# A change to a kernel

A Trainium2 kernel in Tile. Each change is traced through the code before it is run; then its result is given, and at the end why.

## The inputs

From the reference program:

~~~python
kernel_name = 'mk_gps_d1_gnn_r8_096f5d'
~~~

The reference program's inputs, by name, type and shape:

~~~text
x: float32 [1250, 512]
src: int32 [40000]
dst: int32 [40000]
L0_gnn_gate_W: float32 [512, 4]
L0_gnn_gate_b: float32 [4]
L0_gnn_Wl: float32 [4, 2, 512, 512]
L0_gnn_bl: float32 [4, 2, 512]
L0_gnn_Wr: float32 [4, 2, 512, 512]
L0_mix_ln1_g: float32 [2, 512]
L0_mix_ln1_b: float32 [2, 512]
L0_mix_ln2_g: float32 [2, 512]
L0_mix_ln2_b: float32 [2, 512]
L0_mix_Wq: float32 [2, 512, 512]
L0_mix_bq: float32 [2, 512]
L0_mix_Wk: float32 [2, 512, 512]
L0_mix_bk: float32 [2, 512]
L0_mix_Wv: float32 [2, 512, 512]
L0_mix_bv: float32 [2, 512]
L0_mix_Wo: float32 [2, 512, 512]
L0_mix_bo: float32 [2, 512]
L0_mix_proj: float32 [2, 256, 64]
L0_mix_W1: float32 [2, 512, 2048]
L0_mix_b1: float32 [2, 2048]
L0_mix_W2: float32 [2, 2048, 512]
L0_mix_b2: float32 [2, 512]
~~~

## The kernel

This version passes the check below. Parts that the changes do not touch are left out, as marked.

~~~python
from contextlib import ExitStack
import concourse.bass as bass
import concourse.tile as tile
from concourse import mybir
from concourse.masks import make_identity
F32 = mybir.dt.float32
FR = mybir.dt.float32r
F16 = mybir.dt.float16
I32 = mybir.dt.int32
AF = mybir.ActivationFunctionType
ALU = mybir.AluOpType
AX = mybir.AxisListType
N, D, E = 1250, 512, 40000
TP, NT = 128, 10
NP = NT * TP
KB = 4
H, DH, NBF = 8, 64, 256
NEXP = 4
CH = ((0, 3), (3, 3), (6, 4))
QG = ((0, 2), (2, 1), (3, 2), (5, 1), (6, 2), (8, 2))
NORM = 64.0 ** -0.25
EPS_K = 1e-4
EPS_LN = 1e-5
ROUND = 12582912.0
W = 32
ET = (E + 127) // 128
AW = N + W
def edge_groups(margin=6):
    groups, t = [], 0
    while t < ET:
        e = t + 1
        while e < ET and N * (((e + 1) / ET) ** 2 - (t / ET) ** 2) + margin <= W:
            e += 1
        groups.append((t, e))
        t = e
    return groups
GROUPS = edge_groups()
NG = len(GROUPS)
def f32(ap):
    return ap.bitcast(F32)
def weave(*streams):
    order = sorted((k / n, j) for j, (_, n) in enumerate(streams) for k in range(n))
    for _, j in order:
        next(streams[j][0], None)
    for g, _ in streams:
        for _ in g:
            pass
def rows(t):
    return min(TP, N - t * TP)
def width(c):
    return min(CH[c][1] * TP, N - CH[c][0] * TP)
class Net:
    def __init__(self, tc, io):
        self.tc, self.nc, self.io = tc, tc.nc, io
        self.adds = []
        self.ctx = ExitStack()
        nc = self.nc
        self.const = self.pool("const", 1)
        self.small = self.pool("small", 2)
        self.dram = self.pool("scratch", 1, bass.MemoryType.DRAM)
        self.ps = self.pool("ps", 2, bass.MemoryType.PSUM)
        self.ident = self.const.tile([128, 128], F32, name="ident")
        make_identity(nc, self.ident)
        self.ones_col = self.const.tile([128, 128], F32, name="ones_col")
        nc.gpsimd.memset(self.ones_col, 1.0)
        self.ones_r = self.const.tile([128, 256], FR, name="ones_r")
        nc.gpsimd.memset(self.ones_r.bitcast(F32), 1.0)
        self.epsk = self.const.tile([128, 1], F32, name="epsk")
        nc.gpsimd.memset(self.epsk, EPS_K)
        self.blk = self.const.tile([128, 2], FR, name="blk")
        nc.gpsimd.memset(self.blk.bitcast(F32), 0.0)
        for r in range(2):
            nc.gpsimd.memset(self.blk[r * 64 : r * 64 + 64, r : r + 1].bitcast(F32), 1.0)
    def pool(self, name, bufs, space=None, ctx=None, side=None):
        kw = {} if space is None else {"space": space}
        if space != bass.MemoryType.DRAM:
            kw["reuse_waits"] = "tile"
        return (ctx or self.ctx).enter_context(self.tc.tile_pool(name=name, bufs=bufs, side=side, **kw))
    def psum(self, tag, bufs):
        return self.ps.tile([128, 512], F32, name=tag, tag=tag, bufs=bufs)
    def load_vectors(self):
        nc, io = self.nc, self.io
        row = 0
        self.vcol = {}
        with self.tc.tile_pool(name="vec", bufs=1) as vp:
            raw = vp.tile([128, 128], F32, name="vraw")
# ... lines 87 to 96 left out
            self.vecs = self.const.tile([128, 128], F32, name="vecs")
            nc.vector.tensor_copy(self.vecs, pt[:, :128])
    def vec(self, name, i, m):
        c = self.vcol[name, i] + m
        return self.vecs[:, c : c + 1]
    def bcast(self, pool, ap, name):
        t = pool.tile([128, D], F32, name=name)
        self.nc.gpsimd.dma_start(t, ap.partition_broadcast(128))
        return t
    def split_w(self, pool, src, shape, name, bufs, stage=None, eng=None):
        nc = self.nc
        f = pool.tile(shape, F32, name=name + "f", tag=name + "f", bufs=stage or bufs)
        (eng or nc.sync).dma_start(f, src)
        hi = pool.tile(shape, FR, name=name + "h", tag=name + "h", bufs=bufs)
        lo = pool.tile(shape, FR, name=name + "l", tag=name + "l", bufs=bufs)
        nc.scalar.copy(hi, f)
        nc.gpsimd.tensor_sub(lo, f, f32(hi))
        return hi, lo
    def mm3(self, out, pairs):
        nc = self.nc
        n = len(pairs)
        for i, ((lh, ll), (rh, rl)) in enumerate(pairs):
            nc.tensor.matmul(out, lh, rh, start=i == 0, stop=False)
            nc.tensor.matmul(out, lh, rl, start=False, stop=False)
            nc.tensor.matmul(out, ll, rh, start=False, stop=i == n - 1)
    def ln_stats(self, xs, p=TP):
        nc, nt = self.nc, len(xs)
        small = lambda nm, *s: self.small.tile([TP, 4, *s], F32, name=nm)[:p, :nt]
        mv = small("mv", 2)
        for j, x in enumerate(xs):
            st = self.small.tile([TP, 6], F32, name="bst")[:p]
# ... lines 128 to 139 left out
    def normalize(self, out, x, rstd, nb, j):
        self.nc.vector.tensor_scalar(
            out, x, rstd[:, j : j + 1], nb[:, j : j + 1], op0=ALU.mult, op1=ALU.add
        )
    def transpose_split(self, zs, hi, lo, gb=None, work=None):
        nc = self.nc
        w = len(zs) * TP
        for kb in range(KB):
            pt = self.psum("tr", 2)
            for j, z in enumerate(zs):
                nc.tensor.transpose(
                    pt[:, j * TP : (j + 1) * TP], z[:, kb * 128 : (kb + 1) * 128], self.ident[:TP, :TP]
                )
            if gb is None:
                nc.scalar.copy(hi[:, kb, :w], pt[:, :w])
                nc.vector.tensor_sub(lo[:, kb, :w], pt[:, :w], f32(hi[:, kb, :w]))
            else:
                g, b, i = gb
                full = work("tfull")
                nc.scalar.activation(
                    full[:, :w], pt[:, :w], AF.Identity, bias=self.vec(b, i, kb), scale=self.vec(g, i, kb)
                )
                nc.vector.tensor_copy(hi[:, kb, :w], full[:, :w])
                nc.vector.tensor_sub(lo[:, kb, :w], full[:, :w], f32(hi[:, kb, :w]))
    def chunk_tile(self, c):
        return [self.yp.tile([128, KB, CH[c][1] * TP], FR, name="yc", tag=f"yc{c}", bufs=2) for _ in range(2)]
    def norm_transposed(self, xs, c, gb, work):
        rstd, nb = self.ln_stats(xs)
        zs = []
        for j, x in enumerate(xs):
            z = work("z")
            self.normalize(z, x, rstd, nb, j)
            zs.append(z)
        hi, lo = self.chunk_tile(c)
        self.transpose_split(zs, hi, lo, gb, work)
        return hi, lo
    def mix(self, layers=2, before=None, side=None):
        nc, io = self.nc, self.io
        self.xm_d = [self.dram.tile([NT, TP, D], F32, name=f"xm_d{i}") for i in range(3)]
        self.xt_d = [self.dram.tile([2, 128, KB, width(c)], F32, name=f"xt_d{c}") for c in range(3)]
        with ExitStack() as cx:
            self.yp = self.pool("y", 1, ctx=cx)
            self.op = self.pool("o", 1, ctx=cx)
            y = [None] * 3
            with ExitStack() as c1:
                self.work = self.pool("front", 1, ctx=c1)
                for c, (t0, n) in enumerate(CH):
                    xs, zs = [], []
                    for t in range(t0, t0 + n):
                        x = self.work.tile([TP, D], F32, name="x0", tag="x0", bufs=5)
                        if rows(t) < TP:
                            nc.gpsimd.memset(x[96:TP], 0.0)
                        nc.sync.dma_start(x[: rows(t)], io["x"][t * TP : t * TP + rows(t), :])
                        xs.append(x)
                    rstd, nb = self.ln_stats(xs)
                    for j, t in enumerate(range(t0, t0 + n)):
                        z = self.work.tile([TP, D], F32, name="xn", tag="xn", bufs=5)
                        self.normalize(z, xs[j], rstd, nb, j)
                        nc.scalar.dma_start(self.xm_d[0][t], z)
                        zs.append(z)
                    hi = self.work.tile([128, KB, 512], FR, name="xth", tag="xth", bufs=1)
                    lo = self.work.tile([128, KB, 512], FR, name="xtl", tag="xtl", bufs=1)
                    self.transpose_split(zs, hi, lo)
                    self.gates(c, hi, lo, self.work)
                    nc.scalar.dma_start(self.xt_d[c][0], f32(hi[:, :, : width(c)]))
                    nc.scalar.dma_start(self.xt_d[c][1], f32(lo[:, :, : width(c)]))
                    y[c] = self.norm_transposed(zs, c, ("ln1_g", "ln1_b", 0), lambda nm: self.work.tile([128, 512], F32, name=nm, tag="wt", bufs=8))
            for i in range(layers):
                with ExitStack() as c2:
                    x1, y2 = self.attention(i, y, self.pool("att", 1, ctx=c2))
                if before is not None and i == layers - 1:
                    before()
                with ExitStack() as c2:
                    y = self.mlp(i, x1, y2, self.pool("mlp", 1, ctx=c2), i == layers - 1, side)
    def attention(self, i, y, ap):
        nc, io = self.nc, self.io
        def yk(kb, c):
            w = CH[c][1] * TP
            return y[c][0][:, kb, :w], y[c][1][:, kb, :w]
        def yt(kb, t):
            c = 0 if t < 3 else 1 if t < 6 else 2
            o = (t - CH[c][0]) * TP
            return y[c][0][:, kb, o : o + TP], y[c][1][:, kb, o : o + TP]
        def f32t(nm, shape=(128, 512)):
            return ap.tile(list(shape), F32, name=nm, tag="f", bufs=8)
        def frt(nm):
            return ap.tile([128, 512], FR, name=nm, tag="r", bufs=10)
        PH = ap.tile([128, NBF], FR, name="PH")
        PL = ap.tile([128, NBF], FR, name="PL")
        pr = ap.tile([128, 2, DH], F32, name="praw")
        nc.scalar.dma_start(pr, io["proj"][i].rearrange("(b p) d -> p b d", p=128))
        pt = self.psum("tr", 2)
# ... lines 232 to 236 left out
        vt = ap.tile([TP, NT, H, 66], F32, name="vt")
        nc.gpsimd.memset(vt[:, :, :, 64:65], 1.0)
        nc.gpsimd.memset(vt[:, :, :, 65:66], 0.0)
        sv = ap.tile([66, H], F32, name="sv")
        def values():
            bv = f32t("bv")
            nc.gpsimd.dma_start(bv, io["bv"][i].partition_broadcast(128))
            W = []
            for kb in range(KB):
                f, hi, lo = f32t("wvf"), frt("wvh"), frt("wvl")
                nc.sync.dma_start(f, io["Wv"][i][kb * 128 : (kb + 1) * 128, :])
                nc.scalar.copy(hi, f)
                nc.gpsimd.tensor_sub(lo, f, f32(hi))
                W.append((hi, lo))
            yield
            for t in range(NT):
                pv = self.psum("mm", 3)
                self.mm3(pv[:TP, :], [(yt(kb, t), W[kb]) for kb in range(KB)])
                nc.vector.tensor_tensor(
                    vt[:, t, :, 0:64],
# ... lines 257 to 259 left out
                )
                yield
            acc = ap.tile([TP, H * 66], F32, name="vacc", tag="stk", bufs=7)
            v2 = vt.rearrange("p t h d -> p t (h d)")
            nc.gpsimd.tensor_add(acc, v2[:, 0], v2[:, 1])
            for t in range(2, NT):
                nc.gpsimd.tensor_add(acc[: rows(t)], acc[: rows(t)], v2[: rows(t), t])
            yield
            pv = self.psum("mm", 3)
            for h in range(H):
# ... lines 270 to 274 left out
        on = [self.op.tile([TP, n, D], F32, name="on", tag=f"on{c}", bufs=1) for c, (_, n) in enumerate(CH)]
        T, dg, cx = {}, {}, {}
        def project(nm, m):
            WH, WL = self.split_w(
                ap, io["W" + nm][i][:, m * 128 : (m + 1) * 128].rearrange("(kb p) f -> p kb f", p=128),
                [128, KB, 128], "wp", 2, 1,
            )
            bias = self.vec("b" + nm, i, m)
            for r in range(2):
                T[nm, 2 * m + r] = ap.tile([128, NP], FR, name="stk", tag="stk", bufs=7)
            d = ap.tile([TP, NT, 2], F32, name="dg", tag="dg" + nm, bufs=2)
            dg[nm, 2 * m], dg[nm, 2 * m + 1] = d[:, :, 0], d[:, :, 1]
            yield
            for c, (t0, n) in enumerate(CH):
                wd, s = n * TP, t0 * TP
                pq = self.psum("mm", 3)
                self.mm3(pq[:, :wd], [((WH[:, kb, :], WL[:, kb, :]), yk(kb, c)) for kb in range(KB)])
                full = f32t("qfull")
                nc.scalar.activation(full[:, :wd], pq[:, :wd], AF.Identity, bias=bias)
                for r in range(2):
                    S = T[nm, 2 * m + r]
                    rs, ro = slice(r * 64, r * 64 + 64), slice(64 - r * 64, 128 - r * 64)
                    nc.vector.tensor_copy(S[rs, s : s + wd], full[rs, :wd])
                    nc.gpsimd.tensor_sub(S[ro, s : s + wd], full[rs, :wd], f32(S[rs, s : s + wd]))
                sq = f32t("sq")
                nc.scalar.activation(sq[:, :wd], full[:, :wd], AF.Square)
                sqh, sql = frt("sqh"), frt("sql")
                nc.scalar.copy(sqh[:, :wd], sq[:, :wd])
                nc.gpsimd.tensor_sub(sql[:, :wd], sq[:, :wd], f32(sqh[:, :wd]))
                yield
                pd = self.psum("mm", 3)
                nc.tensor.matmul(pd[0:2, :wd], self.blk, sqh[:, :wd], start=True, stop=False)
                nc.tensor.matmul(pd[0:2, :wd], self.blk, sql[:, :wd], start=False, stop=True)
                dT = ap.tile([2, 512], F32, name="dT", tag="dT", bufs=1)
                nc.scalar.mul(dT[:, :wd], pd[0:2, :wd], 0.5 * NORM * NORM)
                pt = self.psum("tr", 2)
                for j in range(n):
                    nc.tensor.transpose(pt[:TP, j * 2 : j * 2 + 2], dT[:, j * TP : (j + 1) * TP], self.ident[:2, :2])
                nc.vector.tensor_copy(
                    d[:, t0 : t0 + n, :], pt[:TP, : n * 2].rearrange("p (t f) -> p t f", f=2)
                )
                yield
        def dash(S, t0, n):
            ps = self.psum("ds", 3)
            for j in range(n):
                t = t0 + j
                o = ps[:TP, j * NBF : (j + 1) * NBF]
                nc.tensor.matmul(o, S[:, t * TP : (t + 1) * TP], PH, start=True, stop=False)
                nc.tensor.matmul(o, S[:, t * TP : (t + 1) * TP], PL, start=False, stop=True)
            return ps
        def keys(h):
            S = T["k", h]
            nm = ap.tile([TP, 6], F32, name="nm", tag="nm", bufs=2)
            es = []
            for g in range(5):
                ps = dash(S, 2 * g, 2)
                mx = ap.tile([TP, 2], F32, name="mx", tag="mx", bufs=3)
# ... lines 332 to 347 left out
                eh = ap.tile([TP, 2, NBF], FR, name="eh", tag="eh", bufs=5)
                el = ap.tile([TP, 2, NBF], FR, name="el", tag="el", bufs=5)
# ... lines 350 to 353 left out
            m1 = ap.tile([TP, 1], F32, name="m1", tag="m1", bufs=2)
# ... lines 355 to 359 left out
            m2 = ap.tile([1, 1], F32, name="m2", tag="m2", bufs=2)
# ... lines 361 to 364 left out
            nmx = ap.tile([TP, 1], F32, name="nmx", tag="nmx", bufs=2)
            nc.vector.tensor_copy(nmx, pb[:TP, 0:1])
            u = ap.tile([TP, NT], F32, name="u", tag="u", bufs=2)
# ... lines 368 to 373 left out
            cf = ap.tile([TP, NT], F32, name="cf", tag="cf", bufs=2)
            nc.scalar.activation(cf, u, AF.Exp, bias=nmx, scale=-1.0)
            ch = ap.tile([TP, NT, 66], FR, name="cvh", tag="cvh", bufs=1)
            cl = ap.tile([TP, NT, 66], FR, name="cvl", tag="cvl", bufs=1)
            for a, b in ((0, 5), (5, 10)):
                cv = ap.tile([TP, 5, 66], F32, name="cv", tag="cv", bufs=1)
# ... lines 380 to 383 left out
                nc.vector.tensor_sub(cl[:, a:b], cv, f32(ch[:, a:b]))
            yield
            pc = self.psum("mm", 3)
            o = pc[:66, :NBF]
            for t in range(NT):
                k = slice(0, rows(t))
# ... lines 390 to 393 left out
            cT = ap.tile([66, NBF], F32, name="cT", tag="cT", bufs=1)
# ... lines 395 to 399 left out
            cxh = ap.tile([128, 2, 66], FR, name="cxh", tag="cxh", bufs=2)
            cxl = ap.tile([128, 2, 66], FR, name="cxl", tag="cxl", bufs=2)
# ... lines 402 to 406 left out
        def queries(h, then=None):
            S = T["q", h]
            et, qps, ots = {}, {}, {}
            def features(c):
                t0, n = CH[c]
                for g0, gn in QG:
# ... lines 413 to 415 left out
                    mx = ap.tile([TP, 2], F32, name="mx", tag="mx", bufs=3)
# ... lines 417 to 420 left out
                    nb = ap.tile([TP, 2], F32, name="nbq", tag="nbq", bufs=3)
# ... lines 422 to 448 left out
            def combine(c):
                wd = CH[c][1] * TP
                cxh, cxl = cx[h]
                po = self.psum("mm", 3)
                self.mm3(po[:66, :wd], [((cxh[:, b, :], cxl[:, b, :]), qps[c][b]) for b in range(2)])
                ots[c] = f32t("oT")
                nc.scalar.copy(ots[c][:66, :wd], po[:66, :wd])
            def divide(c):
# ... lines 457 to 463 left out
                rc = ap.tile([TP, 4], F32, name="rc", tag="rc", bufs=2)
# ... lines 465 to 479 left out
        def load_wo():
            WoH = [ap.tile([128, NP], FR, name="woh", tag="stk", bufs=7) for _ in range(2)]
            WoL = [ap.tile([128, NP], FR, name="wol", tag="stk", bufs=7) for _ in range(2)]
            for kb in range(KB):
                cs = slice(kb % 2 * D, kb % 2 * D + D)
                f = f32t("wof")
                nc.sync.dma_start(f, io["Wo"][i][kb * 128 : (kb + 1) * 128, :])
                nc.scalar.copy(WoH[kb // 2][:, cs], f)
                nc.gpsimd.tensor_sub(WoL[kb // 2][:, cs], f, f32(WoH[kb // 2][:, cs]))
                wo.append((WoH[kb // 2][:, cs], WoL[kb // 2][:, cs]))
            self.bo = ap.tile([128, D], F32, name="bo", tag="stk", bufs=7)
            nc.gpsimd.dma_start(self.bo, io["bo"][i].partition_broadcast(128))
        def attn_out(c):
            t0, n = CH[c]
            oh, ol = self.chunk_tile(c)
            self.transpose_split([on[c][:, j, :] for j in range(n)], oh, ol)
            xt = self.op.tile([TP, n, D], F32, name="x1", tag=f"on{c}", bufs=1)
            for j in range(n):
                t = t0 + j
                sl = slice(j * TP, (j + 1) * TP)
                po = self.psum("mm", 3)
                self.mm3(po, [((oh[:, kb, sl], ol[:, kb, sl]), wo[kb]) for kb in range(KB)])
                xb = f32t("xb")
                nc.sync.dma_start(xb, self.xm_d[i][t])
                nc.gpsimd.tensor_add(xb, xb, self.bo)
                x1[t] = xt[:, j, :]
                nc.vector.tensor_add(x1[t], po, xb)
            y2[c] = self.norm_transposed(x1[t0 : t0 + n], c, ("ln2_g", "ln2_b", i), f32t)
        weave((values(), 13), (project("k", 0), 7))
        weave((keys(0), 9), (project("q", 0), 7))
        for h in range(H):
# ... lines 511 to 515 left out
            if h // 2 < 3:
                streams.append((project("kq"[h % 2], h // 2 + 1), 7))
            weave(*streams)
        return x1, y2
    def mlp(self, i, x1, y2, mp, last, side=None):
        nc, io = self.nc, self.io
        def weights(m):
            W1 = self.split_w(
                mp, io["W1"][i][:, m * 128 : (m + 1) * 128].rearrange("(kb p) f -> p kb f", p=128),
                [128, KB, 128], "w1", 2,
            )
            W2 = self.split_w(mp, io["W2"][i][m * 128 : (m + 1) * 128, :], [128, D], "w2", 3, 2)
            return W1, W2
# ... lines 529 to 531 left out
        def work_tile(nm):
            return mp.tile([128, 512], F32, name=nm, tag="wt", bufs=6)
        for c in range(3):
# ... lines 535 to 537 left out
            acc = [self.psum("mm" if j < 2 else "ds", 3) for j in range(n)]
            def hidden(m):
                nonlocal ready
                (W1H, W1L), W2 = ready
                ph = self.psum("ds", 3)
                self.mm3(
                    ph[:, :wd],
                    [((W1H[:, kb, :], W1L[:, kb, :]), (y2h[:, kb, :wd], y2l[:, kb, :wd])) for kb in range(KB)],
                )
                if m < 15 or c < 2:
                    ready = weights((m + 1) % 16)
                full = mp.tile([128, 512], F32, name="hf", tag="hf", bufs=2)
                nc.scalar.activation(full[:, :wd], ph[:, :wd], AF.Gelu, bias=self.vec("b1", i, m))
                hh = mp.tile([128, 512], FR, name="hh", tag="hh", bufs=2)
                hl = mp.tile([128, 512], FR, name="hl", tag="hl", bufs=2)
                nc.vector.tensor_copy(hh[:, :wd], full[:, :wd])
                nc.vector.tensor_sub(hl[:, :wd], full[:, :wd], f32(hh[:, :wd]))
                return hh, hl, *W2
# ... lines 556 to 583 left out
    def prep_edges(self):
        nc, io = self.nc, self.io
        ep = self.const
        self.slo = ep.tile([128, ET], F32, name="slo")
        self.key = ep.tile([128, ET], F32, name="key")
        self.base = ep.tile([1, NG], F32, name="base")
        self.base_i = ep.tile([1, NG], I32, name="base_i")
        self.ctl = ep.tile([1, 2], I32, name="ctl")
        self.io_s = ep.tile([128, TP], F16, name="io_s")
        self.io_k = ep.tile([128, NT, W], F16, name="io_k")
# ... lines 594 to 597 left out
        with self.tc.tile_pool(name="edge", bufs=1) as p:
# ... lines 599 to 601 left out
            for nm in ("src", "dst"):
                raw = p.tile([128, 3, 128], I32, name=nm + "_i")
# ... lines 604 to 612 left out
                f[nm] = p.tile([128, 3, 128], F32, name=nm + "_f")
# ... lines 614 to 616 left out
            shi = p.tile([128, 3, 128], F32, name="shi")
            slo = p.tile([128, 3, 128], F32, name="slo_t")
            mn = p.tile([128, 3], F32, name="mn")
# ... lines 620 to 628 left out
            for x in (slo, shi, f["dst"]):
                pt = self.psum("mm", 3)
# ... lines 631 to 636 left out
            shi_e = p.tile([128, ET], F32, name="shi_e")
            nc.vector.tensor_copy(shi_e, tabs[1][:, :ET])
            dst_e = p.tile([128, ET], F32, name="dst_e")
# ... lines 640 to 644 left out
            row = p.tile([1, ET], F32, name="row")
# ... lines 646 to 650 left out
            pb = self.psum("mm", 3)
            nc.tensor.matmul(pb[:, :ET], self.ones_col[0:1, :], row, start=True, stop=True)
            rel = p.tile([128, ET], F32, name="rel")
            nc.vector.tensor_sub(rel, dst_e, pb[:, :ET])
            nc.vector.scalar_tensor_tensor(self.key, rel, float(NT), shi_e, op0=ALU.mult, op1=ALU.add)
            mx = p.tile([128, 1], F32, name="mx")
# ... lines 657 to 659 left out
            self.span = ep.tile([1, 1], F32, name="span")
            nc.vector.tensor_reduce(self.span, pt[0:1, :128], AX.X, ALU.max)
    def add_group(self, g, A, p, base, psum):
        nc = self.nc
        a, b = GROUPS[g]
        pt = psum()
        for t in range(a, b):
            ks = p.tile([128, TP], F16, name="ks", tag="ks", bufs=4)
            kd = p.tile([128, NT, W], F16, name="kd", tag="kd", bufs=4)
# ... lines 669 to 682 left out
    def decide(self, dmax):
        nc = self.nc
        v = self.small.tile([1, 4], F32, name="dv")
        nc.vector.tensor_reduce(v[:, 0:1], dmax, AX.X, ALU.max)
        nc.vector.tensor_scalar(v[:, 0:1], v[:, 0:1], 2048.0, None, op0=ALU.is_ge)
        nc.vector.tensor_scalar(v[:, 1:2], self.span, float(W), None, op0=ALU.is_ge)
        nc.vector.tensor_tensor(v[:, 2:3], v[:, 0:1], v[:, 1:2], op=ALU.max)
        nc.vector.tensor_scalar(v[:, 3:4], self.span, 1.0 / W, 1.0, op0=ALU.mult, op1=ALU.add)
        nc.vector.tensor_copy(self.ctl, v[:, 2:4])
    def general_A(self, A):
# ... lines 693 to 695 left out
        with self.tc.For_i(0, trips, 1):
            self.adds = []
            with self.tc.tile_pool(name="gen", bufs=1) as p:
# ... lines 699 to 704 left out
    def gates(self, c, hi, lo, p):
        nc, io = self.nc, self.io
        t0, n = CH[c]
        w = n * TP
        if c == 0:
            self.gw = self.const.tile([TP, NT, NEXP], F32, name="gw")
            self.gWH, self.gWL = self.split_w(
                p, io["gate_W"].rearrange("(kb p) f -> p kb f", p=128), [128, KB, NEXP], "gw_", 1, eng=nc.scalar
            )
            self.gb = p.tile([128, NEXP], F32, name="gb")
            nc.gpsimd.dma_start(self.gb, io["gate_b"].partition_broadcast(128))
        pl = self.psum("mm", 3)
        self.mm3(
            pl[:NEXP, :w],
            [((self.gWH[:, kb, :], self.gWL[:, kb, :]), (hi[:, kb, :w], lo[:, kb, :w])) for kb in range(KB)],
        )
        lt = p.tile([NEXP, 512], F32, name="lt", tag="lt", bufs=1)
        nc.scalar.copy(lt[:, :w], pl[:NEXP, :w])
        pt = self.psum("tr", 2)
        for j in range(n):
            nc.tensor.transpose(
                pt[:TP, j * NEXP : (j + 1) * NEXP], lt[:, j * TP : (j + 1) * TP], self.ident[:NEXP, :NEXP]
            )
        small = lambda nm, *s: self.small.tile([TP, 4, *s], F32, name=nm)[:, :n]
        bc = lambda a: a.unsqueeze(2).to_broadcast([TP, n, NEXP])
        g = small("gl", NEXP)
        nc.vector.tensor_tensor(
            g, pt[:TP, : n * NEXP].rearrange("p (t e) -> p t e", e=NEXP),
            self.gb[:TP].unsqueeze(1).to_broadcast([TP, n, NEXP]), op=ALU.add,
        )
        m = small("gm")
        nc.vector.tensor_reduce(m, g, AX.X, ALU.max)
        nc.vector.tensor_tensor(g, g, bc(m), op=ALU.subtract)
        nc.scalar.activation(g, g, AF.Exp)
        s = small("gs")
        nc.vector.tensor_reduce(s, g, AX.X, ALU.add)
        nc.vector.reciprocal(s, s)
        nc.vector.tensor_tensor(g, g, bc(s), op=ALU.mult)
        rank = small("grank", NEXP)
        nc.vector.memset(rank, 0.0)
        for a in range(NEXP):
            for b in range(a + 1, NEXP):
                ge = small("gge")
                nc.vector.tensor_tensor(ge, g[:, :, a], g[:, :, b], op=ALU.is_ge)
                nc.vector.tensor_add(rank[:, :, b], rank[:, :, b], ge)
                nc.vector.tensor_scalar(ge, ge, -1.0, 1.0, op0=ALU.mult, op1=ALU.add)
                nc.vector.tensor_add(rank[:, :, a], rank[:, :, a], ge)
        nc.vector.tensor_scalar(rank, rank, 2.0, None, op0=ALU.is_lt)
        nc.vector.tensor_tensor(self.gw[:, t0 : t0 + n, :], g, rank, op=ALU.mult)
    def aggregate(self, A, slow, p):
        nc, ivn = self.nc, self.ivn
        parts = 2 if slow else 1
        self.ag_d = [self.dram.tile([2, 128, KB, n * TP], F32, name=f"ag_d{c}{slow}") for c, (_, n) in enumerate(CH)]
        self.A_d = self.dram.tile([parts, NT, TP, NT * TP], F32, name=f"A_d{slow}")
        dmax = p.tile([1, 3], F32, name="dmax")
        xh = p.tile([TP, NT, D], FR, name="xnh")
        xl = p.tile([TP, NT, D], FR, name="xnl")
        for t in range(NT):
            f = p.tile([TP, D], F32, name="xnf", tag="xnf", bufs=3)
# ... lines 764 to 766 left out
        for c, (t0, n) in enumerate(CH):
            w = n * TP
            ac = []
            for k in range(parts):
                a = p.tile([TP, 4, NT, TP], FR, name="ac", tag="ac", bufs=parts)
# ... lines 772 to 779 left out
            pd = self.psum("mm", 3)
# ... lines 781 to 787 left out
            inv = p.tile([128, 512], F32, name="inv", tag="inv", bufs=2)[:, :w]
            pos = p.tile([128, 512], F32, name="pos", tag="pos", bufs=1)[:, :w]
# ... lines 790 to 797 left out
            for fb in range(KB):
                pa = self.psum("mm", 3)
# ... lines 800 to 805 left out
                full = p.tile([128, 512], F32, name="agf", tag="agf", bufs=2)[:, :w]
                nc.vector.tensor_mul(full, pa[:, :w], inv)
                hi = p.tile([128, 512], FR, name="agh", tag="agh", bufs=2)[:, :w]
                lo = p.tile([128, 512], FR, name="agl", tag="agl", bufs=2)[:, :w]
# ... lines 810 to 815 left out
    def layers(self, slow, p):
        nc, io, ivn = self.nc, self.io, self.ivn
        parts = 2 if slow else 1
        acc = []
        def residuals():
            for t in range(NT):
                a = p.tile([TP, D], F32, name="acc", tag="acc", bufs=NT)
                nc.scalar.dma_start(a, self.xm_d[2][t])
                b = p.tile([TP, D], F32, name="accx", tag="r", bufs=2)
                r_ = rows(t)
                nc.scalar.dma_start(b[:r_], io["x"][t * TP : t * TP + r_, :])
                nc.gpsimd.tensor_add(a[:r_], a[:r_], b[:r_])
                acc.append(a)
            self.final_consts(p)
        def weight(src):
            return [self.split_w(p, src[kb * 128 : (kb + 1) * 128, :], [128, D], "w", 10, 3) for kb in range(KB)]
        def first(e):
            wl, wr = weight(io["Wl"][e, 0]), weight(io["Wr"][e, 0])
            hs = []
            for c in range(3):
                w = width(c)
                act = []
                for d in (self.ag_d[c], self.xt_d[c]):
                    pr = []
                    for k in range(2):
                        us = []
                        for kb in range(KB):
                            a = p.tile([128, D], FR, name="sact", tag="sz", bufs=27)
                            nc.sync.dma_start(f32(a[:, :w]), d[k][:, kb, :w])
                            us.append(a)
                        pr.append(us)
                    act.append(pr)
                hi = p.tile([128, KB, w], FR, name=f"hh{c}")
                lo = p.tile([128, KB, w], FR, name=f"hl{c}")
                for m in range(KB):
                    ms = slice(m * 128, (m + 1) * 128)
                    ph = self.psum("mm", 3)
                    self.mm3(
                        ph[:, :w],
                        [
                            ((wt[kb][0][:, ms], wt[kb][1][:, ms]), (ac[0][kb][:, :w], ac[1][kb][:, :w]))
                            for wt, ac in ((wl, act[0]), (wr, act[1]))
                            for kb in range(KB)
                        ],
                    )
                    full = p.tile([128, 512], F32, name="hfull", tag="hfull", bufs=2)
                    nc.scalar.activation(full[:, :w], ph[:, :w], AF.Relu, bias=self.vec("bl", e, m))
                    nc.vector.tensor_copy(hi[:, m, :w], full[:, :w])
                    nc.vector.tensor_sub(lo[:, m, :w], full[:, :w], f32(hi[:, m, :w]))
                hs.append((hi, lo))
            return hs
        def ht(hs, kb, t):
            c = 0 if t < 3 else 1 if t < 6 else 2
            o = (t - CH[c][0]) * TP
            return hs[c][0][:, kb, o : o + rows(t)], hs[c][1][:, kb, o : o + rows(t)]
        def second(e, hs):
            wl, wr = weight(io["Wl"][e, 1]), weight(io["Wr"][e, 1])
            bl = p.tile([128, D], F32, name="bl1", tag="bl1", bufs=1)
# ... lines 874 to 877 left out
            for t in range(NT):
# ... lines 879 to 881 left out
                zh = p.tile([128, D], FR, name="zh", tag="sz", bufs=27)[:r_]
                zl = p.tile([128, D], FR, name="zl", tag="sz", bufs=27)[:r_]
# ... lines 884 to 886 left out
            for dt in range(NT):
                at = []
                for k in range(parts):
                    a = p.tile([TP, NT, TP], FR, name="at", tag=f"at{k}", bufs=3 - parts)
# ... lines 891 to 893 left out
                pr = self.psum("mm", 3)
                self.mm3(pr[:m_, :], [(ht(hs, kb, dt), wr[kb]) for kb in range(KB)])
                u = p.tile([TP, D], F32, name="u", tag="u", bufs=2)[:m_]
# ... lines 897 to 906 left out
                r = p.tile([TP, D], F32, name="r", tag="r", bufs=2)[:m_]
# ... lines 908 to 913 left out
    def final_consts(self, p):
        nc = self.nc
        self.jm = p.tile([TP, 3, 16], F32, name="jm")
        nc.gpsimd.iota(self.jm, pattern=[[0, 3], [1, 16]], base=-16, channel_multiplier=0,
                       allow_small_or_imprecise_dtypes=True)
        self.j16 = p.tile([TP, 2, 16], F32, name="j16")
        nc.gpsimd.iota(self.j16, pattern=[[0, 2], [1, 16]], base=0, channel_multiplier=0,
                       allow_small_or_imprecise_dtypes=True)
    def final(self, x1, p, out):
# ... lines 923 to 925 left out
        z = p.tile([TP, D], F32, name="z", tag="zf", bufs=2)[:n]
        self.normalize(z, x1, rstd, nb, 0)
        small = lambda nm, *s, dt=F32: self.small.tile([TP, *s], dt, name=nm)[:n]
# ... lines 929 to 951 left out
        fl = small("ffl", 3)
# ... lines 953 to 971 left out
    def run(self):
        tc, nc = self.tc, self.nc
        with self.ctx:
            self.load_vectors()
            ax = ExitStack()
            def before():
                self.A16 = self.pool("A16", 1, ctx=ax, side="right").tile([TP, NT, AW], F16, name="A16")
                nc.gpsimd.memset(self.A16, 0.0)
                self.prep_edges()
            def side(step, p):
                for g in range(NG * step // 48, NG * (step + 1) // 48):
                    self.add_group(g, self.A16, p, self.base_i, lambda: self.psum("tr", 2))
            self.mix(before=before, side=side)
            self.ivn = self.const.tile([TP, NT], F32, name="ivn")
# ... lines 986 to 991 left out
            with tc.If(flag > 0):
                with ExitStack() as cx:
                    A32 = self.pool("A32", 1, ctx=cx).tile([TP, NT, AW], F32, name="A32")
# ... lines 995 to 998 left out
_INS = [
# ... lines 1000 to 1004 left out
def kernel(**inputs):
# ... lines 1006 to 1009 left out
    arrays, io = {}, {}
    for name in _INS:
# ... lines 1012 to 1014 left out
        io[short] = nc.dram_tensor("in_" + name, a.shape, mybir.dt.from_np(a.dtype), kind="ExternalInput").ap()
    io["out"] = nc.dram_tensor("out", (N, D), F32, kind="ExternalOutput").ap()
# ... lines 1017 to 1021 left out
~~~

## The check

Each version is built for the chip and then run in the instruction-level simulator with its race detector on. The run must end, and the outputs must be finite and agree with the reference within bounds. A version can fail by a data race, a semaphore race, a deadlock, NaN or inf, wrong values, a read of memory that it has not written, or a refusal by the build. The simulator fills memory that was never written with NaN and refuses most reads of bytes that still belong to an earlier tile. Tile gives a tile its slot at its first write; tiles of one tag take their slots in the order in which the code first writes them, while other ready work may be reordered; a deadlock over slots is found when the kernel is built.

## Change 1, to the kernel above

~~~diff
--- before.py
+++ after.py
@@ -17,6 +17,7 @@
 H, DH, NBF = 8, 64, 256
 NEXP = 4
 CH = ((0, 3), (3, 3), (6, 4))
+PIECES = tuple((s, min(256, N - s)) for s in range(0, N, 256))
 QG = ((0, 2), (2, 1), (3, 2), (5, 1), (6, 2), (8, 2))
 NORM = 64.0 ** -0.25
 EPS_K = 1e-4
@@ -49,6 +50,11 @@
     return min(TP, N - t * TP)
 def width(c):
     return min(CH[c][1] * TP, N - CH[c][0] * TP)
+def take(g, n):
+    for _ in range(n):
+        next(g, None)
+        yield
+FILL = (6, 4)
 class Net:
     def __init__(self, tc, io):
         self.tc, self.nc, self.io = tc, tc.nc, io
@@ -61,10 +67,9 @@
         self.ps = self.pool("ps", 2, bass.MemoryType.PSUM)
         self.ident = self.const.tile([128, 128], F32, name="ident")
         make_identity(nc, self.ident)
-        self.ones_col = self.const.tile([128, 128], F32, name="ones_col")
+        self.ones_r = self.const.tile([128, 128], FR, name="ones_r")
+        self.ones_col = f32(self.ones_r)
         nc.gpsimd.memset(self.ones_col, 1.0)
-        self.ones_r = self.const.tile([128, 256], FR, name="ones_r")
-        nc.gpsimd.memset(self.ones_r.bitcast(F32), 1.0)
         self.epsk = self.const.tile([128, 1], F32, name="epsk")
         nc.gpsimd.memset(self.epsk, EPS_K)
         self.blk = self.const.tile([128, 2], FR, name="blk")
@@ -176,7 +181,10 @@
     def mix(self, layers=2, before=None, side=None):
         nc, io = self.nc, self.io
         self.xm_d = [self.dram.tile([NT, TP, D], F32, name=f"xm_d{i}") for i in range(3)]
-        self.xt_d = [self.dram.tile([2, 128, KB, width(c)], F32, name=f"xt_d{c}") for c in range(3)]
+        self.xt_d = self.dram.tile([2, 128, KB, NP], F32, name="xt_d")
+        self.xr_d = self.dram.tile([NEXP, KB, 128, NP], F32, name="xr_d")
+        fx = ExitStack()
+        self.fill = self.own_terms(self.pool("fill", 1, ctx=fx, side="right"))
         with ExitStack() as cx:
             self.yp = self.pool("y", 1, ctx=cx)
             self.op = self.pool("o", 1, ctx=cx)
@@ -201,16 +209,42 @@
                     lo = self.work.tile([128, KB, 512], FR, name="xtl", tag="xtl", bufs=1)
                     self.transpose_split(zs, hi, lo)
                     self.gates(c, hi, lo, self.work)
-                    nc.scalar.dma_start(self.xt_d[c][0], f32(hi[:, :, : width(c)]))
-                    nc.scalar.dma_start(self.xt_d[c][1], f32(lo[:, :, : width(c)]))
+                    cols = slice(t0 * TP, t0 * TP + n * TP)
+                    nc.scalar.dma_start(self.xt_d[0][:, :, cols], f32(hi[:, :, : n * TP]))
+                    nc.scalar.dma_start(self.xt_d[1][:, :, cols], f32(lo[:, :, : n * TP]))
                     y[c] = self.norm_transposed(zs, c, ("ln1_g", "ln1_b", 0), lambda nm: self.work.tile([128, 512], F32, name=nm, tag="wt", bufs=8))
             for i in range(layers):
                 with ExitStack() as c2:
                     x1, y2 = self.attention(i, y, self.pool("att", 1, ctx=c2))
-                if before is not None and i == layers - 1:
-                    before()
+                if i == layers - 1:
+                    for _ in self.fill:
+                        pass
+                    fx.close()
+                    if before is not None:
+                        before()
                 with ExitStack() as c2:
                     y = self.mlp(i, x1, y2, self.pool("mlp", 1, ctx=c2), i == layers - 1, side)
+    def own_terms(self, p):
+        nc, io = self.nc, self.io
+        for s, w in PIECES:
+            xt = [p.tile([128, KB, 256], FR, name="fx", tag=f"fx{k}", bufs=1) for k in range(2)]
+            for k in range(2):
+                nc.sync.dma_start(f32(xt[k][:, :, :w]), self.xt_d[k][:, :, s : s + w])
+            for e in range(NEXP):
+                for m in range(KB):
+                    WH, WL = self.split_w(
+                        p, io["Wr"][e, 0][:, m * 128 : (m + 1) * 128].rearrange("(kb p) f -> p kb f", p=128),
+                        [128, KB, 128], "fw", 2, 1,
+                    )
+                    ps = self.psum("fl", 1)
+                    self.mm3(
+                        ps[:, :w],
+                        [((WH[:, kb, :], WL[:, kb, :]), (xt[0][:, kb, :w], xt[1][:, kb, :w])) for kb in range(KB)],
+                    )
+                    o = p.tile([128, 256], F32, name="fo", tag="fo", bufs=2)
+                    nc.scalar.copy(o[:, :w], ps[:, :w])
+                    nc.scalar.dma_start(self.xr_d[e, m][:, s : s + w], o[:, :w])
+                    yield
     def attention(self, i, y, ap):
         nc, io = self.nc, self.io
         def yk(kb, c):
@@ -221,9 +255,9 @@
             o = (t - CH[c][0]) * TP
             return y[c][0][:, kb, o : o + TP], y[c][1][:, kb, o : o + TP]
         def f32t(nm, shape=(128, 512)):
-            return ap.tile(list(shape), F32, name=nm, tag="f", bufs=8)
-        def frt(nm):
-            return ap.tile([128, 512], FR, name=nm, tag="r", bufs=10)
+            return ap.tile(list(shape), F32, name=nm, tag="f", bufs=7)
+        def frt(nm, shape=(128, 512)):
+            return ap.tile(list(shape), FR, name=nm, tag="r", bufs=11)
         PH = ap.tile([128, NBF], FR, name="PH")
         PL = ap.tile([128, NBF], FR, name="PL")
         pr = ap.tile([128, 2, DH], F32, name="praw")
@@ -250,7 +284,7 @@
                 W.append((hi, lo))
             yield
             for t in range(NT):
-                pv = self.psum("mm", 3)
+                pv = self.psum("mm", 2)
                 self.mm3(pv[:TP, :], [(yt(kb, t), W[kb]) for kb in range(KB)])
                 nc.vector.tensor_tensor(
                     vt[:, t, :, 0:64],
@@ -259,13 +293,13 @@
                     op=ALU.add,
                 )
                 yield
-            acc = ap.tile([TP, H * 66], F32, name="vacc", tag="stk", bufs=7)
+            acc = ap.tile([TP, H * 66], F32, name="vacc", tag="stk", bufs=6)
             v2 = vt.rearrange("p t h d -> p t (h d)")
             nc.gpsimd.tensor_add(acc, v2[:, 0], v2[:, 1])
             for t in range(2, NT):
                 nc.gpsimd.tensor_add(acc[: rows(t)], acc[: rows(t)], v2[: rows(t), t])
             yield
-            pv = self.psum("mm", 3)
+            pv = self.psum("mm", 2)
             for h in range(H):
                 nc.tensor.matmul(
                     pv[:66, h : h + 1], acc[:, h * 66 : (h + 1) * 66], self.ones_col[:, 0:1], start=True, stop=True
@@ -275,19 +309,21 @@
         on = [self.op.tile([TP, n, D], F32, name="on", tag=f"on{c}", bufs=1) for c, (_, n) in enumerate(CH)]
         T, dg, cx = {}, {}, {}
         def project(nm, m):
-            WH, WL = self.split_w(
-                ap, io["W" + nm][i][:, m * 128 : (m + 1) * 128].rearrange("(kb p) f -> p kb f", p=128),
-                [128, KB, 128], "wp", 2, 1,
+            wf, WH, WL = f32t("wf", (128, KB, 128)), frt("wh", (128, KB, 128)), frt("wl", (128, KB, 128))
+            nc.sync.dma_start(
+                wf, io["W" + nm][i][:, m * 128 : (m + 1) * 128].rearrange("(kb p) f -> p kb f", p=128)
             )
+            nc.scalar.copy(WH, wf)
+            nc.gpsimd.tensor_sub(WL, wf, f32(WH))
             bias = self.vec("b" + nm, i, m)
             for r in range(2):
-                T[nm, 2 * m + r] = ap.tile([128, NP], FR, name="stk", tag="stk", bufs=7)
+                T[nm, 2 * m + r] = ap.tile([128, NP], FR, name="stk", tag="stk", bufs=6)
             d = ap.tile([TP, NT, 2], F32, name="dg", tag="dg" + nm, bufs=2)
             dg[nm, 2 * m], dg[nm, 2 * m + 1] = d[:, :, 0], d[:, :, 1]
             yield
             for c, (t0, n) in enumerate(CH):
                 wd, s = n * TP, t0 * TP
-                pq = self.psum("mm", 3)
+                pq = self.psum("mm", 2)
                 self.mm3(pq[:, :wd], [((WH[:, kb, :], WL[:, kb, :]), yk(kb, c)) for kb in range(KB)])
                 full = f32t("qfull")
                 nc.scalar.activation(full[:, :wd], pq[:, :wd], AF.Identity, bias=bias)
@@ -302,10 +338,10 @@
                 nc.scalar.copy(sqh[:, :wd], sq[:, :wd])
                 nc.gpsimd.tensor_sub(sql[:, :wd], sq[:, :wd], f32(sqh[:, :wd]))
                 yield
-                pd = self.psum("mm", 3)
+                pd = self.psum("mm", 2)
                 nc.tensor.matmul(pd[0:2, :wd], self.blk, sqh[:, :wd], start=True, stop=False)
                 nc.tensor.matmul(pd[0:2, :wd], self.blk, sql[:, :wd], start=False, stop=True)
-                dT = ap.tile([2, 512], F32, name="dT", tag="dT", bufs=1)
+                dT = f32t("dT")[0:2]
                 nc.scalar.mul(dT[:, :wd], pd[0:2, :wd], 0.5 * NORM * NORM)
                 pt = self.psum("tr", 2)
                 for j in range(n):
@@ -383,7 +419,7 @@
                 nc.vector.tensor_copy(ch[:, a:b], cv)
                 nc.vector.tensor_sub(cl[:, a:b], cv, f32(ch[:, a:b]))
             yield
-            pc = self.psum("mm", 3)
+            pc = self.psum("mm", 2)
             o = pc[:66, :NBF]
             for t in range(NT):
                 k = slice(0, rows(t))
@@ -449,7 +485,7 @@
             def combine(c):
                 wd = CH[c][1] * TP
                 cxh, cxl = cx[h]
-                po = self.psum("mm", 3)
+                po = self.psum("mm", 2)
                 self.mm3(po[:66, :wd], [((cxh[:, b, :], cxl[:, b, :]), qps[c][b]) for b in range(2)])
                 ots[c] = f32t("oT")
                 nc.scalar.copy(ots[c][:66, :wd], po[:66, :wd])
@@ -478,8 +514,8 @@
         x1, y2 = [None] * NT, [None] * 3
         wo = []
         def load_wo():
-            WoH = [ap.tile([128, NP], FR, name="woh", tag="stk", bufs=7) for _ in range(2)]
-            WoL = [ap.tile([128, NP], FR, name="wol", tag="stk", bufs=7) for _ in range(2)]
+            WoH = [ap.tile([128, NP], FR, name="woh", tag="stk", bufs=6) for _ in range(2)]
+            WoL = [ap.tile([128, NP], FR, name="wol", tag="stk", bufs=6) for _ in range(2)]
             for kb in range(KB):
                 cs = slice(kb % 2 * D, kb % 2 * D + D)
                 f = f32t("wof")
@@ -487,7 +523,7 @@
                 nc.scalar.copy(WoH[kb // 2][:, cs], f)
                 nc.gpsimd.tensor_sub(WoL[kb // 2][:, cs], f, f32(WoH[kb // 2][:, cs]))
                 wo.append((WoH[kb // 2][:, cs], WoL[kb // 2][:, cs]))
-            self.bo = ap.tile([128, D], F32, name="bo", tag="stk", bufs=7)
+            self.bo = ap.tile([128, D], F32, name="bo", tag="stk", bufs=6)
             nc.gpsimd.dma_start(self.bo, io["bo"][i].partition_broadcast(128))
         def attn_out(c):
             t0, n = CH[c]
@@ -497,7 +533,7 @@
             for j in range(n):
                 t = t0 + j
                 sl = slice(j * TP, (j + 1) * TP)
-                po = self.psum("mm", 3)
+                po = self.psum("mm", 2)
                 self.mm3(po, [((oh[:, kb, sl], ol[:, kb, sl]), wo[kb]) for kb in range(KB)])
                 xb = f32t("xb")
                 nc.sync.dma_start(xb, self.xm_d[i][t])
@@ -515,6 +551,7 @@
                 streams.append((keys(h + 1), 9))
             if h // 2 < 3:
                 streams.append((project("kq"[h % 2], h // 2 + 1), 7))
+            streams.append((take(self.fill, FILL[i]), FILL[i]))
             weave(*streams)
         return x1, y2
     def mlp(self, i, x1, y2, mp, last, side=None):
@@ -535,7 +572,7 @@
             t0, n = CH[c]
             wd = width(c)
             y2h, y2l = y2[c]
-            acc = [self.psum("mm" if j < 2 else "ds", 3) for j in range(n)]
+            acc = [self.psum("mm" if j < 2 else "ds", 2 if j < 2 else 3) for j in range(n)]
             def hidden(m):
                 nonlocal ready
                 (W1H, W1L), W2 = ready
@@ -627,7 +664,7 @@
                 nc.vector.tensor_reduce(mn[r, b], f["dst"][r, b], AX.X, ALU.min)
             tabs = []
             for x in (slo, shi, f["dst"]):
-                pt = self.psum("mm", 3)
+                pt = self.psum("mm", 2)
                 for b in range(3):
                     n = 128 if b < 2 else full + 1
                     nc.tensor.transpose(pt[:, b * 128 : b * 128 + n], x[:n, b, :], self.ident[:n, :n])
@@ -648,7 +685,7 @@
             for g, (a, b) in enumerate(GROUPS):
                 nc.gpsimd.tensor_copy(row[:, a:b], self.base[:, g : g + 1].to_broadcast([1, b - a]))
             nc.vector.tensor_copy(self.base_i, self.base)
-            pb = self.psum("mm", 3)
+            pb = self.psum("mm", 2)
             nc.tensor.matmul(pb[:, :ET], self.ones_col[0:1, :], row, start=True, stop=True)
             rel = p.tile([128, ET], F32, name="rel")
             nc.vector.tensor_sub(rel, dst_e, pb[:, :ET])
@@ -713,7 +750,7 @@
             )
             self.gb = p.tile([128, NEXP], F32, name="gb")
             nc.gpsimd.dma_start(self.gb, io["gate_b"].partition_broadcast(128))
-        pl = self.psum("mm", 3)
+        pl = self.psum("mm", 2)
         self.mm3(
             pl[:NEXP, :w],
             [((self.gWH[:, kb, :], self.gWL[:, kb, :]), (hi[:, kb, :w], lo[:, kb, :w])) for kb in range(KB)],
@@ -777,7 +814,7 @@
                         nc.vector.tensor_sub(a[:, j], src, f32(ac[0][:, j]))
                     nc.scalar.dma_start(self.A_d[k, t0 + j], f32(a[:, j]).rearrange("p t d -> p (t d)"))
                 ac.append(a)
-            pd = self.psum("mm", 3)
+            pd = self.psum("mm", 2)
             seq = [(k, t) for k in range(parts) for t in range(NT)]
             for q, (k, t) in enumerate(seq):
                 nc.tensor.matmul(
@@ -796,7 +833,7 @@
                 nc.tensor.transpose(pt[:TP, j : j + 1], inv[0:1, j * TP : (j + 1) * TP], self.ident[0:1, 0:1])
             nc.vector.tensor_copy(ivn[:, t0 : t0 + n], pt[:TP, :n])
             for fb in range(KB):
-                pa = self.psum("mm", 3)
+                pa = self.psum("mm", 2)
                 fs = slice(fb * 128, (fb + 1) * 128)
                 seq = [(x, k, t) for t in range(NT) for x, k in ((xh, 0), (xl, 0), (xh, 1))[: parts + 1]]
                 for q, (x, k, t) in enumerate(seq):
@@ -830,36 +867,35 @@
         def weight(src):
             return [self.split_w(p, src[kb * 128 : (kb + 1) * 128, :], [128, D], "w", 10, 3) for kb in range(KB)]
         def first(e):
-            wl, wr = weight(io["Wl"][e, 0]), weight(io["Wr"][e, 0])
+            wl = weight(io["Wl"][e, 0])
             hs = []
             for c in range(3):
                 w = width(c)
                 act = []
-                for d in (self.ag_d[c], self.xt_d[c]):
-                    pr = []
-                    for k in range(2):
-                        us = []
-                        for kb in range(KB):
-                            a = p.tile([128, D], FR, name="sact", tag="sz", bufs=27)
-                            nc.sync.dma_start(f32(a[:, :w]), d[k][:, kb, :w])
-                            us.append(a)
-                        pr.append(us)
-                    act.append(pr)
+                for k in range(2):
+                    us = []
+                    for kb in range(KB):
+                        a = p.tile([128, D], FR, name="sact", tag="sz", bufs=27)
+                        nc.sync.dma_start(f32(a[:, :w]), self.ag_d[c][k][:, kb, :w])
+                        us.append(a)
+                    act.append(us)
                 hi = p.tile([128, KB, w], FR, name=f"hh{c}")
                 lo = p.tile([128, KB, w], FR, name=f"hl{c}")
                 for m in range(KB):
                     ms = slice(m * 128, (m + 1) * 128)
-                    ph = self.psum("mm", 3)
+                    ph = self.psum("mm", 2)
                     self.mm3(
                         ph[:, :w],
                         [
-                            ((wt[kb][0][:, ms], wt[kb][1][:, ms]), (ac[0][kb][:, :w], ac[1][kb][:, :w]))
-                            for wt, ac in ((wl, act[0]), (wr, act[1]))
+                            ((wl[kb][0][:, ms], wl[kb][1][:, ms]), (act[0][kb][:, :w], act[1][kb][:, :w]))
                             for kb in range(KB)
                         ],
                     )
-                    full = p.tile([128, 512], F32, name="hfull", tag="hfull", bufs=2)
-                    nc.scalar.activation(full[:, :w], ph[:, :w], AF.Relu, bias=self.vec("bl", e, m))
+                    full = p.tile([128, 512], F32, name="hfull", tag="hfull", bufs=4)
+                    s = CH[c][0] * TP
+                    nc.scalar.dma_start(full[:, :w], self.xr_d[e, m][:, s : s + w])
+                    nc.vector.tensor_add(full[:, :w], full[:, :w], ph[:, :w])
+                    nc.scalar.activation(full[:, :w], full[:, :w], AF.Relu, bias=self.vec("bl", e, m))
                     nc.vector.tensor_copy(hi[:, m, :w], full[:, :w])
                     nc.vector.tensor_sub(lo[:, m, :w], full[:, :w], f32(hi[:, m, :w]))
                 hs.append((hi, lo))
@@ -891,7 +927,7 @@
                     nc.sync.dma_start(f32(a).rearrange("p t d -> p (t d)"), self.A_d[k, dt])
                     at.append(a)
                 m_ = rows(dt)
-                pr = self.psum("mm", 3)
+                pr = self.psum("mm", 2)
                 self.mm3(pr[:m_, :], [(ht(hs, kb, dt), wr[kb]) for kb in range(KB)])
                 u = p.tile([TP, D], F32, name="u", tag="u", bufs=2)[:m_]
                 nc.vector.tensor_add(u, pr[:m_, :], bl[:m_, :])
~~~

### Trace

1. The diff in order.
 - Constants: `PIECES` gives (0,256), (256,256), (512,256), (768,256), (1024,226). `take` and `FILL = (6, 4)` are new.
 - `ones_r` shrinks from 256 to 128 columns, and `ones_col` becomes its F32 view.
 - `xt_d` becomes one DRAM tile of `NP` columns; `xr_d` is new. Pool `fill` sits on the right side and is closed before `before()`.
 - The front writes `xt_d` by `cols`. `own_terms` uses tags `fx0`, `fx1`, `fwf`, `fwh`, `fwl`, `fo` and PSUM tag `fl`.
 - Attention: `f` goes 8 to 7, `r` 10 to 11, `stk` 7 to 6, PSUM `mm` 3 to 2. `project` takes its weights from `f` and `r`, and `dT` from `f`.
 - The head loop gains the fill stream. `mlp`, `prep_edges`, `gates`, `aggregate` and `second` only change `mm` to 2.
 - `first` drops `wr` and the `xt_d` loads; it reads `xr_d` and adds it.

2. PSUM. The printed tags come to mm 2 + tr 2 + ds 3 + fl 1 = 8 banks, against 3 + 2 + 3 before. Each tile is 512 F32 = 2 KiB, one bank, and the Trainium skill's PSUM page gives eight banks per partition. In `mlp`, a chunk of four needs mm, mm, ds, ds, plus `ph` in the third ds. The banks fit.

3. Does `ones_col` as a view lose its writer? `nc.gpsimd.memset(self.ones_col, 1.0)` writes all 128 columns through the view. The printed readers use `[:, 0:1]` and `[0:1, :]`, both inside. Other readers of `ones_r` are in lines left out of `aggregate` and `keys`; this stays unjudged.

4. Are the bytes of `xt_d` written before the fill reads them? Chunk columns are 0..383, 384..767 and 768..1279, each written for k = 0 and 1. `transpose_split` fills `hi` and `lo` through `w = n * TP`, and the tail of the last x tile is cleared by `memset(x[96:TP], 0.0)` before the load. The pieces read 0..1249. The generator starts only when the head loop first draws from it, after the front is emitted. Covered.

5. Is all of `xr_d` written? 5 pieces × 4 experts × 4 blocks = 80 steps. The loop draws 8 × 6 + 8 × 4 = 80, and `for _ in self.fill` drains any rest. `first` reads s = 0, 384, 768 with widths 384, 384, 482, ending at 1250. The last piece ends at 1250 too. The new add has one PSUM input, `ph`, which is legal on VectorE.

6. `stk` with six slots. In h = 0 the live tiles are q0, q1, k1, k2, k3, with `vacc` already read: five. In h = 1 they are q1, k2, k3, q2, q3. `load_wo` needs five; its call is in the left-out lines before the fill stream. With only q7 live it makes six. Nothing printed contradicts that.

7. Space. `fill` adds 2 × 4096 + 2048 + 4 × 2048 + 2 × 1024 = 20480 bytes. Attention gives back 2048 (`f`) + 5120 (`stk`) + 10240 (`wp`) + 2048 (`dT`), takes 2048 for `r`, and 1024 comes from the ones tiles. Net growth is 2048 bytes. The total cannot be formed, since tiles in `features` and `final` are left out.

8. Tag `r`, bufs 11, in the first weave: `weave((values(), 13), (project("k", 0), 7))`. `values` step 0 writes `wvh` and `wvl` for kb = 0..3: eight tiles. Each is read by `[(yt(kb, t), W[kb]) for kb in range(KB)]` for every t from 0 to 9, so none is released before the matmuls of t = 9. `project` step 0 writes `WH` and `WL`: ten tiles. Both are read by `pq` up to c = 2.

9. When does `project` next need `r`? Weave keys: project step 1 is at 1/7 = 0.143, between values steps 1 (0.077) and 2 (0.154). It writes `sqh`, slot 11, then `sql`, a twelfth tile. Eleven slots are live: eight W, `WH`, `WL`, `sqh`. `sqh` is itself read by `tensor_sub(sql, ...)` and by the first `pd` matmul, so it cannot go first. The old code had 8 + 2 = 10 = bufs here, because `WH` and `WL` lived under `wp`. That explains the old constant: the change adds two long-lived tiles and one slot.

10. Can `values` run on to t = 9 and free its W slots while `sql` waits? Tiles of tag `mm` are first written in code order.
 - c = 0: `pd` (step 2, 0.286) can take its slot through the matmul on `sqh`, but stays held for the matmul on `sql`. The other mm slot could still carry t = 3 and onward.
 - c = 1: project step 3 (0.429) emits `pq`, then `sqh` and `sql`. Under tag `r` the new `sqh` comes after the waiting `sql`, so it is not written.
 - Project step 4 (4/7 = 0.571) emits the second `pd`, whose first write reads that `sqh`.
 - Values steps 8, 9 and 10 (0.615, 0.692, 0.769) are t = 7, 8, 9; their `pv` tiles follow this `pd` in tag `mm`.

 So t = 9 waits for `pd` of c = 1, that waits for `sqh` of c = 1, that for `sql` of c = 0, and that for a slot which only t = 9 or `project` c = 2 can free. `project` c = 2's `pq` is also behind that `pd` in tag `mm`. The ring is closed.

11. Could reordering escape it? Other ready work may move, but first writes within `r` and within `mm` may not. A W tile has readers at t = 9, and `WH`/`WL` have readers at c = 2 (step 5, 0.714). The left-out lines of `values` at that place lie inside the bias addition and its store to `vt`; they cannot shorten the W lifetimes, whose reader is printed.

12. Remaining place: `f` with seven. `norm_transposed` on chunk 2 holds four `z` and one `tfull`, five in all. This closes for that call; uses in `features` are left out.

13. Weighing. Fill coverage, PSUM banks and `stk` hold on the printed lines; the space total stays open. The twelve-tile demand on eleven `r` slots occurs in layer 0's first weave and is fixed by the code order of `r` and `mm`, on every schedule. The forecast is a slot deadlock found while the kernel is built.

Verdict before the run: it deadlocks (chance of passing: 5 in 100).

### Result

The version deadlocked.

~~~text
DeadlockException: Deadlock detected!
Tile sql_831 (needed by I-833, InstTensorTensor from kernel.py::339) is waiting for a slot of tag 'r' of pool 'att' (bufs=11); all of that tag's slots are held by sqh_830, wh_787, wl_788, wvh_763, wvh_769, wvh_775, wvh_781, wvl_764, wvl_770, wvl_776, wvl_782.
Tile mm_925 (needed by I-926, InstMatmult from kernel.py::124) is waiting for a slot of tag 'mm' (without tag= or offset=, a tile's tag is its name) of pool 'ps' (bufs=2); all of that tag's slots are held by mm_862, mm_900.
If the tiles on a line above must be live at the same time, raise bufs= for their tag or give some of them another tag.
  line 1053, in kernel: with tile.TileContext(nc) as tc:
~~~

## Trying a fix

Steps 8 to 10 already found this fault. `sql_831` is the twelfth `r` tile; the eleven holders are the eight `wvh`/`wvl`, `wh_787`, `wl_788` and `sqh_830`, while `mm_925` waits behind `mm_862` and `mm_900`. The repair must remove one `r` tile; forming the low part inside `sq` does so without another 2048 bytes.

~~~diff
--- before.py
+++ after.py
@@ -333,13 +333,13 @@
                     nc.vector.tensor_copy(S[rs, s : s + wd], full[rs, :wd])
                     nc.gpsimd.tensor_sub(S[ro, s : s + wd], full[rs, :wd], f32(S[rs, s : s + wd]))
-                sq = f32t("sq")
-                nc.scalar.activation(sq[:, :wd], full[:, :wd], AF.Square)
-                sqh, sql = frt("sqh"), frt("sql")
-                nc.scalar.copy(sqh[:, :wd], sq[:, :wd])
-                nc.gpsimd.tensor_sub(sql[:, :wd], sq[:, :wd], f32(sqh[:, :wd]))
+                sq = ap.tile([128, 512], FR, name="sq", tag="f", bufs=7)
+                nc.scalar.activation(f32(sq[:, :wd]), full[:, :wd], AF.Square)
+                sqh = frt("sqh")
+                nc.scalar.copy(sqh[:, :wd], f32(sq[:, :wd]))
+                nc.gpsimd.tensor_sub(sq[:, :wd], f32(sq[:, :wd]), f32(sqh[:, :wd]))
                 yield
                 pd = self.psum("mm", 2)
                 nc.tensor.matmul(pd[0:2, :wd], self.blk, sqh[:, :wd], start=True, stop=False)
-                nc.tensor.matmul(pd[0:2, :wd], self.blk, sql[:, :wd], start=False, stop=True)
+                nc.tensor.matmul(pd[0:2, :wd], self.blk, sq[:, :wd], start=False, stop=True)
                 dT = f32t("dT")[0:2]
                 nc.scalar.mul(dT[:, :wd], pd[0:2, :wd], 0.5 * NORM * NORM)
~~~

The first weave now needs 8 + 2 + 1 = 11 `r` tiles, equal to bufs, so `pd` can run and free `sqh`. The subtraction reads and writes the same elements of `sq`, and space does not grow. The new risk is that `sq` holds one of seven `f` slots until `pd`; the left-out uses of `f` and `r` in `queries` could form another ring, and the space total is still open. Passing looks somewhat more likely than not. Chance of passing: 64 in 100.

The patched version was refused by the build.

~~~text
DOES NOT COMPILE: [INTERNAL_ERROR] [NCC_INLA001] Unhandled exception with message: === BIR verification failed ===
Reason: Instruction output is consumed by FP32r matmult I-863 but is not rounded to FP32r
Instruction: I-829
Opcode: Activation
Instruction Source: (Activation: I-829)Source Kernel "kernel:"File "kernel.py",line 336
Output index: 0
Argument AP:
Access Pattern: [[512,128],[1,384]]
Offset: 0
Memory Location: {sq_828}@SB<0,122048>(128x2048)#Internal DebugInfo: <sq_828||[128, 512]>
[cut]
~~~

### A second try, on top of the first

The run shows that the first fault is gone: the message names no slot. The first patch fell short by its own doing. `f32(sq[:, :wd])` made `AF.Square` write F32 into `sq_828`, and the new second matmul on `self.blk` consumed that same tile as FR. The build names Activation I-829 at line 336, width 384, and matmult I-863: the verifier objects to the unrounded write, although the later subtraction overwrites it in FR. Rounding the square would make the low part zero, so the F32 value and the FR low part need separate tiles. `full` is F32, feeds no matmul, and is free once both `S` halves and their low parts are formed. Squaring in it lets `sql` take the `f` tile that `sq` had. Tag `r` still gets only `sqh`, and `f` has the same tile count. The message is cut after the `Memory Location` line.

~~~diff
--- before.py
+++ after.py
@@ -333,13 +333,13 @@
                     nc.vector.tensor_copy(S[rs, s : s + wd], full[rs, :wd])
                     nc.gpsimd.tensor_sub(S[ro, s : s + wd], full[rs, :wd], f32(S[rs, s : s + wd]))
-                sq = ap.tile([128, 512], FR, name="sq", tag="f", bufs=7)
-                nc.scalar.activation(f32(sq[:, :wd]), full[:, :wd], AF.Square)
+                nc.scalar.activation(full[:, :wd], full[:, :wd], AF.Square)
                 sqh = frt("sqh")
-                nc.scalar.copy(sqh[:, :wd], f32(sq[:, :wd]))
-                nc.gpsimd.tensor_sub(sq[:, :wd], f32(sq[:, :wd]), f32(sqh[:, :wd]))
+                sql = ap.tile([128, 512], FR, name="sql", tag="f", bufs=7)
+                nc.scalar.copy(sqh[:, :wd], full[:, :wd])
+                nc.gpsimd.tensor_sub(sql[:, :wd], full[:, :wd], f32(sqh[:, :wd]))
                 yield
                 pd = self.psum("mm", 2)
                 nc.tensor.matmul(pd[0:2, :wd], self.blk, sqh[:, :wd], start=True, stop=False)
-                nc.tensor.matmul(pd[0:2, :wd], self.blk, sq[:, :wd], start=False, stop=True)
+                nc.tensor.matmul(pd[0:2, :wd], self.blk, sql[:, :wd], start=False, stop=True)
                 dT = f32t("dT")[0:2]
                 nc.scalar.mul(dT[:, :wd], pd[0:2, :wd], 0.5 * NORM * NORM)
~~~

Both `sqh` and `sql` are now written only as FR, while F32 writes go to `full`, which no matmul reads. The first weave keeps 11 `r` tiles, and `f` keeps the count that got past slot allocation. The square must now wait for the four reads that form `S`, and `full` lives until the subtraction, so a new ring over `f` or `stk` is possible but unlikely. Other refusals or wrong values may still have been hidden. Chance of passing: 80 in 100.

The patched version passed the check.

The pass confirms that eleven `r` slots suffice once `sql` no longer takes one, and that the FP32r refusal came from the F32 write into `sq`; the patched version was not run on a chip. The patch cures the fault and keeps the change, but the square can no longer overlap the four reads of `full`. The first try's "must remove one `r` tile" is too strong: the message names raising `bufs=` for the tag as another way.

## Why change 1 failed

The deciding rule is that tiles of one tag get slots in the order in which the code first writes them, as stated with the check, and keep them until their last access. Before the change the projection weights had tags of their own in `split_w`, and ten slots met ten tiles. The second fault has its own rule, from the build's verifier: an output such as that of Activation I-829 must be rounded to FP32r when an FP32r matmul consumes it. The rule does not refuse every F32 write: the kernel that passes fills `self.blk` with `nc.gpsimd.memset(self.blk.bitcast(F32), 0.0)`, and FP32r matmuls read it.

On a chip. The build stops while the instructions are being ordered, so no program exists and nothing reaches a chip.

The trace in hindsight. The forecast was right. Steps 8 to 10 decided it.

False in step 10: "the other mm slot could still carry t = 3 and onward" holds for t = 3 and t = 4 only. Weave keys put t = 4 (5/13 = 0.385) last before the c = 1 `pq` at 3/7 = 0.429, and that `pq` then keeps the slot.

The waits through the c = 1 `pd` in step 10 hold, but they are not where the message shows `values` stopped: `values` already stops at t = 5, whose `pv` is `mm_925` and comes before that `pd` in tag `mm`. The trace missed that `qfull` of c = 1 follows `dT` of c = 0 in tag `f`, which keeps the c = 1 `pq` in its slot.

Steps 6 and 12 left `stk` and `f` partly open on left-out lines, and step 7 left the space total open. The pass of the patched version shows that six `stk` slots, seven `f` slots and the space suffice there; it has the same slot counts and as many `f` tiles as the failing version, though some are held longer.

To carry over. When long-lived tiles are moved into a shared tag, add up the tiles live at once across all generators woven together, and check whether the readers that would free them wait behind the starved tile in another shared tag such as `mm`. When a tile is reused to save a slot, check also that no compute instruction writes an unrounded F32 result, as the Activation did here, into a tile that an FP32r matmul reads.
